# A change to a kernel

A Trainium2 kernel in raw Bass. Each change is traced through the code before it is run; then its result is given, and at the end why.

## The inputs

From the reference program:

~~~python
kernel_name = 'mk_decoder_preln_d4_seqx_r8_66ca7a'
~~~

The reference program's inputs, by name, type and shape:

~~~text
x: float32 [1, 1024, 128]
ctx_1024: float32 [1, 6404, 128]
mask_SxS_bc0: bool [1024, 1024]
mask_BxSxS2_if1: int32 [1, 1024, 6404]
mask_BxS2_bk0: bool [1, 6404]
mask_BxS2_if0: int32 [1, 6404]
L0_attn_Wq: float32 [128, 128]
L0_attn_Wk: float32 [32, 128]
L0_attn_Wv: float32 [32, 128]
L0_attn_Wp: float32 [128, 128]
L0_attn_q_gain: float32 [16]
L0_xattn_Wq: float32 [128, 128]
L0_xattn_Wk: float32 [128, 128]
L0_xattn_Wv: float32 [128, 128]
L0_xattn_hist_W: float32 [128, 256]
L0_xattn_hist_b: float32 [256]
L0_xattn_hist_ln_g: float32 [256]
L0_xattn_hist_ln_b: float32 [256]
L0_xattn_ctx_W1: float32 [256, 64]
L0_xattn_ctx_b1: float32 [64]
L0_xattn_ctx_W2: float32 [64, 1]
L0_xattn_ctx_b2: float32 [1]
L0_xattn_kg_W1: float32 [256, 128]
L0_xattn_kg_b1: float32 [128]
L0_xattn_kg_ln_g: float32 [128]
L0_xattn_kg_ln_b: float32 [128]
L0_xattn_kg_W2: float32 [128, 144]
L0_xattn_kg_b2: float32 [144]
L0_xattn_proj_W: float32 [128, 128]
L0_xattn_proj_b: float32 [128]
L0_ffn_Wg: float32 [128, 8]
L0_ffn_W1: float32 [8, 128, 256]
L0_ffn_W2: float32 [8, 256, 128]
L1_attn_time_decay: float32 [128]
L1_attn_time_first: float32 [128]
L1_attn_time_mix_k: float32 [1, 1, 128]
L1_attn_time_mix_v: float32 [1, 1, 128]
L1_attn_time_mix_r: float32 [1, 1, 128]
L1_attn_W_key: float32 [128, 128]
L1_attn_W_value: float32 [128, 128]
L1_attn_W_receptance: float32 [128, 128]
L1_attn_W_output: float32 [128, 128]
L1_xattn_Wq: float32 [128, 128]
L1_xattn_Wk: float32 [128, 128]
L1_xattn_Wv: float32 [128, 128]
L1_xattn_Wo: float32 [128, 128]
L1_xattn_bo: float32 [128]
L1_ffn_W1: float32 [128, 512]
L1_ffn_b1: float32 [512]
L1_ffn_W2: float32 [512, 128]
L1_ffn_b2: float32 [128]
L2_attn_w_qkv: float32 [384, 128]
L2_attn_w_out: float32 [128, 128]
L2_attn_b_out: float32 [128]
L2_attn_proj: float32 [8, 16, 128]
L2_xattn_q_w: float32 [128, 128]
L2_xattn_q_b: float32 [128]
L2_xattn_kv_w: float32 [128, 256]
L2_xattn_kv_b: float32 [256]
L2_xattn_proj_w: float32 [128, 128]
L2_xattn_proj_b: float32 [128]
L2_ffn_gate_w: bfloat16 [32, 128]
L2_ffn_bias: float32 [32]
L2_ffn_W1: bfloat16 [32, 128, 64]
L2_ffn_W3: bfloat16 [32, 128, 64]
L2_ffn_W2: bfloat16 [32, 64, 128]
L2_ffn_sw1: bfloat16 [64, 128]
L2_ffn_sw3: bfloat16 [64, 128]
L2_ffn_sw2: bfloat16 [128, 64]
L3_attn_Wq: float32 [4, 128, 128]
L3_attn_Wk: float32 [4, 128, 128]
L3_attn_Wv: float32 [4, 128, 128]
L3_attn_Wg: float32 [4, 128, 128]
L3_attn_Wo: float32 [4, 128, 128]
L3_attn_W1: float32 [4, 128, 256]
L3_attn_W2: float32 [4, 256, 128]
L3_attn_ln_scale: float32 [128]
L3_attn_ln_bias: float32 [128]
L3_attn_gn_scale: float32 [4, 128]
L3_attn_gn_bias: float32 [4, 128]
L3_xattn_Wk: float32 [128, 128]
L3_xattn_bk: float32 [128]
L3_xattn_Wv: float32 [128, 128]
L3_xattn_bv: float32 [128]
L3_xattn_Wq: float32 [128, 128]
L3_xattn_bq: float32 [128]
L3_xattn_Woff: float32 [80, 128]
L3_xattn_boff: float32 [80]
L3_xattn_Wo: float32 [128, 128]
L3_xattn_bo: float32 [128]
L3_ffn_W1: float32 [8, 128, 512]
L3_ffn_b1: float32 [8, 512]
L3_ffn_W2: float32 [8, 512, 128]
L3_ffn_b2: float32 [8, 128]
~~~

## The kernel

This version passes the check below. Parts that the changes do not touch are left out, as marked.

~~~python
from contextlib import ExitStack
import concourse.bass as bass
from concourse import mybir
P = 128
T = 1024
NT = T // P
D = 128
H = 16
HD = D // H
S = 6404
KT = (S + P - 1) // P
SP = KT * P
BANK = 512
NBANK = 8
# ... lines 15 to 25 left out
class InOrder:
    def __init__(self, eng, sem, base=0):
        self.eng, self.sem, self.base, self.n = eng, sem, base, 0
    def step(self, ins):
        ins.then_inc(self.sem, 1)
        self.n += 1
        self.eng.wait_ge(self.sem, self.base + self.n)
# ... lines 33 to 42 left out
    def sb(self, name, shape, dt=F32):
        return self.ctx.enter_context(self.nc.sbuf_tensor(self.unique(name), shape, dt))
    def sem(self, name):
        sem = self.nc.alloc_semaphore(self.unique(name))
        Stage.used.append(sem)
        return sem
# ... lines 49 to 58 left out
def bc(ap, shape):
    while ap.ndim < len(shape):
        ap = ap.unsqueeze(ap.ndim)
    return ap.to_broadcast(list(shape))
# ... lines 63 to 68 left out
    def sb(self, name, shape, dt=F32):
# ... lines 70 to 75 left out
def setup(k, need):
# ... lines 77 to 81 left out
    with Stage(nc) as s:
# ... lines 83 to 99 left out
        def _(sp):
# ... lines 101 to 103 left out
            for i, (n, r) in enumerate(sw):
                dst = wb_rows[0:r, wide[n], :] if n in wide else w_rows[0:r, i, :]
                sp.dma_start(dst, dr[n]).then_inc(loaded, 16)
# ... lines 107 to 111 left out
        def _(dve):
# ... lines 113 to 122 left out
            for i, (src, dst, r) in enumerate(pieces):
                dve.wait_ge(turned, i + 1)
                nc.vector.tensor_copy(dst, k.ps[0:src.shape[1], i % NBANK, 0:r]).then_inc(kept, 1)
        @block.tensor
        def _(pe):
# ... lines 128 to 130 left out
            for i, (src, dst, r) in enumerate(pieces):
                if i >= NBANK:
                    pe.wait_ge(kept, i - NBANK + 1)
                nc.tensor.transpose(k.ps[0:src.shape[1], i % NBANK, 0:r], src, k.ident[0:r, 0:r]).then_inc(turned, 1)
# ... lines 135 to 182 left out
def load(k, pairs):
    nc = k.nc
    with Stage(nc) as t:
# ... lines 186 to 188 left out
        def _(sp):
            with nc.allow_non_contiguous_dma("a few small vectors lie by partition"):
                for dst, src in pairs:
                    sp.dma_start(dst, src).then_inc(loaded, 16)
            sp.wait_ge(loaded, 16 * len(pairs))
def row(k, name, n, at=0):
    return k.dram[name][at:at + n].partition_broadcast(P)
def project(k, srcT, tiles, w, n, dst, bias=None, act=None):
# ... lines 197 to 199 left out
    with Stage(nc) as s:
# ... lines 201 to 213 left out
        def _(dve):
            for g, ts in enumerate(groups):
                dve.wait_ge(product, g + 1)
                src = k.ps[:, g % NBANK, 0:len(ts) * n].rearrange("p (t n) -> p t n", n=n)
                out = dst[:, ts[0]:ts[0] + len(ts), :]
                if bias is None:
                    nc.vector.tensor_copy(out, src).then_inc(kept, 1)
                else:
                    nc.vector.tensor_tensor(out, src, mid(bias, len(ts)), ALU.add).then_inc(kept, 1)
# ... lines 223 to 239 left out
def project_add(k, srcT, w, bias=None):
    nc = k.nc
    with Stage(nc) as s:
# ... lines 243 to 254 left out
        def _(dve):
            o = InOrder(dve, order)
            for b in range(2):
                part = k.x[:, 4 * b:4 * b + 4, :]
# ... lines 259 to 341 left out
def hash_ffn(k):
# ... lines 343 to 346 left out
    with Stage(nc) as s:
# ... lines 348 to 356 left out
        with Stage(nc) as g:
# ... lines 358 to 365 left out
            def _(dve):
# ... lines 367 to 381 left out
                o.step(nc.vector.tensor_tensor(eq[:], mid(k.iota[:, 0:E], NT), bc(a[:], [P, NT, E]), ALU.is_equal))
# ... lines 383 to 386 left out
def floor(o, nc, out, a, tmp):
    o.step(nc.vector.tensor_scalar(out[:], a[:], ROUND, -ROUND, ALU.add, ALU.add))
    o.step(nc.vector.tensor_tensor(tmp[:], out[:], a[:], ALU.is_gt))
    o.step(nc.vector.tensor_tensor(out[:], out[:], tmp[:], ALU.subtract))
def choice_ffn(k):
# ... lines 392 to 396 left out
    with Stage(nc) as s:
# ... lines 398 to 404 left out
        with Stage(nc) as g:
# ... lines 406 to 440 left out
            def _(dve):
                o = InOrder(dve, order)
# ... lines 443 to 445 left out
                nc.vector.tensor_tensor(cand[:], lg, bc(red[:], [P, NT, E]), ALU.subtract).then_inc(shifted, 1)
# ... lines 447 to 449 left out
                nc.vector.tensor_tensor(probs[:], probs[:], bc(red[:], [P, NT, E]), ALU.mult).then_inc(probs_ready, 1)
# ... lines 451 to 460 left out
                o.step(nc.vector.tensor_tensor(sel[:], sel[:], bc(red[:], [P, NT, E]), ALU.max))
# ... lines 462 to 465 left out
                o.step(nc.vector.tensor_tensor(cand[:], cand[:], bc(red[:], [P, NT, E]), ALU.is_equal))
# ... lines 467 to 469 left out
                o.step(nc.vector.tensor_tensor(cand[:], cand[:], bc(red[:], [P, NT, E]), ALU.is_equal))
# ... lines 471 to 479 left out
def time_mix_average(k, mixed):
    nc, dr = k.nc, k.dram
    with Stage(nc) as s:
# ... lines 483 to 487 left out
        rest = s.sb("rest", [P, 3])
# ... lines 489 to 529 left out
        def _(dve):
            o = InOrder(dve, order)
# ... lines 532 to 536 left out
            o.step(nc.vector.tensor_scalar(rest[:], col[:, 2:5], -1.0, 1.0, ALU.mult, ALU.add))
            for i in range(3):
                o.step(nc.vector.tensor_scalar(mixed[:, i, :], hs[:, 0:T], rest[:, i:i + 1], None, ALU.mult))
# ... lines 540 to 550 left out
            o.step(nc.vector.scalar_tensor_tensor(out=keep[:], in0=m[:, 0:T], scalar=decay[:, 1:2], in1=m[:, 1:T + 1],
                                                  op0=ALU.add, op1=ALU.subtract))
            nc.vector.tensor_tensor(new[:], kk, m[:, 1:T + 1], ALU.subtract).then_inc(to_power, 1)
            o.step(nc.vector.tensor_scalar(uk[:], kk, col[:, 1:2], None, ALU.add))
            o.step(nc.vector.tensor_tensor(top[:], uk[:], m[:, 0:T], ALU.max))
            o.step(nc.vector.tensor_tensor(c1[:], m[:, 0:T], top[:], ALU.subtract))
            nc.vector.tensor_tensor(c2[:], uk[:], top[:], ALU.subtract).then_inc(to_power, 1)
# ... lines 558 to 571 left out
def linear_attention(k):
# ... lines 573 to 575 left out
    with Stage(nc) as s:
# ... lines 577 to 611 left out
        with Stage(nc) as g:
# ... lines 613 to 622 left out
            scores = g.sem("scores")
            prod_ready = g.sem("prod_ready")
            sums = g.sem("sums")
# ... lines 626 to 628 left out
            def _(pe):
                for h in range(HH):
# ... lines 631 to 644 left out
                    last.then_inc(scores, 1)
# ... lines 646 to 651 left out
                    last.then_inc(sums, 1)
# ... lines 653 to 658 left out
            def _(dve):
                o = InOrder(dve, order)
                o.step(nc.vector.memset(v1[:], 1.0))
                o.step(nc.vector.tensor_copy(v1[:, :, :, 0:HW], v[:].rearrange("p t (h d) -> p t h d", h=HH)))
                for h in range(HH):
# ... lines 664 to 667 left out
                    if h >= 1:
                        dve.wait_ge(scores, h)
                    nc.vector.scalar_tensor_tensor(out=feat[:], in0=both, scalar=0.0, in1=low[:],
                                                   op0=ALU.max, op1=ALU.add).then_inc(feat_ready, 1)
                    dve.wait_ge(scores, h + 1)
                    if h >= 1:
                        dve.wait_ge(sums, h)
# ... lines 675 to 681 left out
                    dve.wait_ge(sums, h + 1)
# ... lines 683 to 685 left out
                    nc.vector.tensor_tensor(out[:, :, h * HW:(h + 1) * HW], acc[:, :, 0:HW], bc(z[:], [P, NT, HW]),
# ... lines 687 to 728 left out
def retention_layer(k, i, table, within, powers_in, blocks, head_of):
    nc, dr = k.nc, k.dram
    HH, HW = 8, 16
    with Stage(nc) as s:
# ... lines 733 to 743 left out
        with Stage(nc) as g:
# ... lines 745 to 757 left out
            scores = g.sem("scores")
            prod_ready = g.sem("prod_ready")
            sums = g.sem("sums")
# ... lines 761 to 767 left out
            def _(dve):
                o = InOrder(dve, order)
                cos, sin = (table[:, a].unsqueeze(2).to_broadcast([P, NT, HH, 8]) for a in range(2))
                for j in range(2):
                    src = qkvg[:, :, j * D:(j + 1) * D]
                    x1, x2 = half(src, 0), half(src, 1)
                    o.step(nc.vector.tensor_tensor(four(t1), x1, cos, ALU.mult))
                    o.step(nc.vector.tensor_tensor(four(t2), x2, sin, ALU.mult))
                    o.step(nc.vector.tensor_tensor(half(rot[:, j], 0), four(t1), four(t2), ALU.subtract if j == 0 else ALU.add))
# ... lines 777 to 780 left out
                    else:
                        o.step(nc.vector.tensor_tensor(half(rot[:, j], 1), four(t2), four(t1), ALU.subtract))
# ... lines 783 to 803 left out
                for t in range(NT):
                    dve.wait_ge(scores, t + 1)
                    if t >= 2:
                        dve.wait_ge(sums, t - 1)
                    nc.vector.tensor_tensor(prod[:, t % 2], k.ps[:, 2 * (t % 2):2 * (t % 2) + 2, :].rearrange("p a (h n) -> p (a h) n", n=P),
                                            within[:], ALU.mult).then_inc(prod_ready, 1)
                for b in range(2):
                    dve.wait_ge(sums, 4 * b + 4)
# ... lines 812 to 814 left out
            def _(pe):
# ... lines 816 to 826 left out
                def weigh(t):
# ... lines 828 to 832 left out
                    last.then_inc(scores, 1)
                def add_up(t):
# ... lines 835 to 842 left out
                    last.then_inc(sums, 1)
# ... lines 844 to 848 left out
        with Stage(nc) as g:
# ... lines 850 to 865 left out
            def _(dve):
                o = InOrder(dve, order)
                o.step(nc.vector.tensor_reduce(red[:], y, AX.X, ALU.add))
                o.step(nc.vector.tensor_scalar(red[:], red[:], 1.0 / HW, None, ALU.mult))
                o.step(nc.vector.tensor_tensor(y, y, bc(red[:], [P, NT * HH, HW]), ALU.subtract))
# ... lines 871 to 875 left out
                o.step(nc.vector.tensor_tensor(y, y, bc(red[:], [P, NT * HH, HW]), ALU.mult))
# ... lines 877 to 883 left out
def routed_ffn(k):
# ... lines 885 to 887 left out
    PAIRS = E // 2
    normalise(k)
    with Stage(nc) as s:
        gateT = s.sb("gateT", [E, T])
        spread = s.sb("spread", [E, PAIRS, P])
        wa = s.sb("wa", [P, E, F])
        wb = s.sb("wb", [P, E, F])
        wc = s.sb("wc", [P, PAIRS, D])
        with Stage(nc) as g:
            raw = g.sb("raw", [P, 3, E * F], BF16)
            before = g.sb("before", [P, P])
            bias = g.sb("bias", [P, E])
            load(k, [(raw[:, 0, :].rearrange("p (e f) -> p e f", e=E), dr["L2_ffn_W1"].rearrange("e d f -> d e f")),
                     (raw[:, 1, :].rearrange("p (e f) -> p e f", e=E), dr["L2_ffn_W3"].rearrange("e d f -> d e f")),
                     (raw[:, 2, :].rearrange("p (e d) -> p e d", d=D), dr["L2_ffn_W2"].rearrange("(q b) i d -> (b i) q d", b=2)),
                     (before[:], dr["c_before"]), (bias[:], row(k, "L2_ffn_bias", E)), (spread[:], dr["c_spread"])])
            scores = g.sb("scores", [P, NT, E])
            keys = g.sb("keys", [P, NT, E])
# ... lines 906 to 926 left out
            def _(pe):
# ... lines 928 to 932 left out
                nc.tensor.matmul(k.ps[:, 1, 0:NT * E], before[:], sel[:].rearrange("p t e -> p (t e)"), start=True,
# ... lines 934 to 944 left out
            def _(act):
                act.wait_ge(logits, 1)
                nc.scalar.activation(scores[:].rearrange("p t e -> p (t e)"), k.ps[:, 0, 0:NT * E], ACT.Sigmoid).then_inc(sig, 1)
            @block.vector
            def _(dve):
                o = InOrder(dve, order)
                dve.wait_ge(sig, 1)
                o.step(nc.vector.tensor_tensor(keys[:], scores[:], mid(bias[:], NT), ALU.add))
                for t in range(NT):
                    o.step(nc.vector.max(top8[:, t, :], keys[:, t, :]))
                    o.step(nc.vector.max_index(place[:, t, :], top8[:, t, :], keys[:, t, :]))
                o.step(nc.vector.tensor_copy(placef[:], place[:]))
                for j in range(TOP):
                    dst = sel if j == 0 else eq
                    o.step(nc.vector.tensor_tensor(dst[:], mid(k.iota[:, 0:E], NT), bc(placef[:, :, j], [P, NT, E]), ALU.is_equal))
# ... lines 960 to 965 left out
                o.step(nc.vector.tensor_tensor(scores[:], scores[:], sel[:], ALU.mult))
                o.step(nc.vector.tensor_reduce(red[:], scores[:], AX.X, ALU.add))
                o.step(nc.vector.tensor_scalar(red[:], red[:], 1e-12, None, ALU.max))
                o.step(nc.vector.reciprocal(red[:], red[:]))
                o.step(nc.vector.tensor_tensor(scores[:], scores[:], bc(red[:], [P, NT, E]), ALU.mult))
                dve.wait_ge(counts, 1)
                o.step(nc.vector.tensor_scalar(eq[:].rearrange("p t e -> p (t e)"), k.ps[:, 1, 0:NT * E], float(PLACES), None, ALU.is_lt))
                nc.vector.tensor_tensor(sel[:], scores[:], eq[:], ALU.mult).then_inc(gate_ready, 1)
                dve.wait_ge(turned, 1)
                o.step(nc.vector.tensor_copy(gateT[:], k.ps[0:E, 2:4, :].rearrange("p a b -> p (a b)")))
        with Stage(nc) as g:
# ... lines 977 to 987 left out
            def _(pe):
                def up_products(q):
                    if q >= 1:
                        pe.wait_ge(hid_ready, q)
                    m = P if q < PAIRS else F
                    for b in range(2):
                        ht = k.hT[:, b * BANK:(b + 1) * BANK]
                        a1 = wa[:, 2 * q:2 * q + 2, :] if q < PAIRS else k.wT["L2_ffn_sw1"][:]
                        a3 = wb[:, 2 * q:2 * q + 2, :] if q < PAIRS else k.wT["L2_ffn_sw3"][:]
                        nc.tensor.matmul(k.ps[0:m, b, :], a1, ht, start=True, stop=True)
                        last = nc.tensor.matmul(k.ps[0:m, 2 + b, :], a3, ht, start=True, stop=True)
                        if q < PAIRS:
                            last = nc.tensor.matmul(k.ps[:, 4 + b, :], spread[:, q, :], gateT[:, b * BANK:(b + 1) * BANK],
                                                    start=True, stop=True)
                    last.then_inc(up, 1)
                def down_product(q):
                    pe.wait_ge(hid_ready, q + 1)
                    for t in range(NT):
                        m = P if q < PAIRS else F
                        w = wc[:, q, :] if q < PAIRS else k.wT["L2_ffn_sw2"][:]
                        last = nc.tensor.matmul(k.ps[:, 6 + t // 4, (t % 4) * P:(t % 4 + 1) * P],
                                                hid[0:m, q % 2, t * P:(t + 1) * P], w, start=(q == 0 and t % 4 == 0), stop=(q == PAIRS),
                                                skip_group_check=True)
                    last.then_inc(used, 1)
                for q in range(PAIRS + 1):
# ... lines 1013 to 1015 left out
                down_product(PAIRS)
            @block.scalar
            def _(act):
                for q in range(PAIRS + 1):
                    m = P if q < PAIRS else F
# ... lines 1021 to 1025 left out
            def _(dve):
                for q in range(PAIRS + 1):
                    m = P if q < PAIRS else F
# ... lines 1029 to 1033 left out
                    if q < PAIRS:
# ... lines 1035 to 1038 left out
                o = InOrder(dve, order)
                for b in range(2):
                    part = k.x[:, 4 * b:4 * b + 4, :]
                    dve.wait_ge(used, PAIRS + 1)
                    o.step(nc.vector.tensor_tensor(part, part, k.ps[:, 6 + b, :].rearrange("p (t d) -> p t d", d=D), ALU.add))
PARTS = 6
ONE = PARTS * HD
SHIFT = ONE + 1
ROWS = SHIFT + 3
SLOT = 64
LOW8 = -57344.0
LOWER = 2.0 ** 14
BYTE8 = 251.0
STEP8 = 2.0 ** -8
PAIRS = H // 2
def attend(k, tiles, q, keys, values, out, key_mask=None, mask8=None):
    nc = k.nc
    n_keys = tiles * P
    kgroups = [range(a, min(a + 8, tiles)) for a in range(0, tiles, 8)]
    chunks = [(a, min(a + BANK, n_keys)) for a in range(0, n_keys, BANK)]
    NC, NG = len(chunks), len(kgroups)
# ... lines 1060 to 1070 stand in the diff
            for p in range(1, PAIRS):
                phase(p, p % 2)
            return
        with eng.Fori(0, PAIRS // 2 - 1) as i:
            phase(2 * i + 1, 1)
            phase(2 * i + 2, 0)
        phase(PAIRS - 1, 1)
    with Stage(nc) as s:
        kstack = s.sb("kstack", [P, tiles, 2, SLOT], BF16)
        qstack = s.sb("qstack", [P, 2, NT, 2, SLOT], BF16)
        kturned = s.sb("kturned", [P, 2, n_keys], BF16)
        qturned = s.sb("qturned", [P, 2, T], BF16)
        vstack = s.sb("vstack", [P, 2, tiles, 2, HD + 1])
        left = s.sb("left", [P, max(tiles, NT), 2, HD])
        probs = s.sb("probs", [P, 4, T])
        maxima = s.sb("maxima", [P, 2 * NT, NC])
        shift = s.sb("shift", [P, 2 * NT])
        shift_left = s.sb("shift_left", [P, 2 * NT])
        empty = s.sb("empty", [P, 2, 2 * NT])
        sums = s.sb("sums", [P, BANK])
# ... lines 1091 to 1096 stand in the diff
        ring_filled = s.sem("ring_filled")
        ring_free = s.sem("ring_free")
        dve_order = s.sem("dve_order")
        shift_ready = s.sem("shift_ready")
        scores_filled = s.sem("scores_filled")
        probs_ready = s.sem("probs_ready")
        unit_done = s.sem("unit_done")
        sums_taken = s.sem("sums_taken")
        block = s.block()
        def ring(j):
# ... lines 1107 to 1168 stand in the diff
                bank = ring(j)
                pe.wait_ge(ring_free, base + max(j - 2, 0)) if not (isinstance(base, int) and base + max(j - 2, 0) == 0) else None
                turned = k.ps[:, bank, :].bitcast(BF16)
                if item[0] == "keys":
                    if item[1] == 0:
                        pe.wait_ge(stacks_ready, pp + 1)
                    for m, t in enumerate(kgroups[item[1]]):
                        last = nc.tensor.transpose(turned[:, m * P:(m + 1) * P],
                                                   kstack[:, t].rearrange("p a r -> p (a r)"), k.ident16[:])
                elif item[0] == "queries":
                    if item[1] == 1:
                        pe.wait_ge(shift_ready, pp + 1)
                    for t in range(NT):
                        last = nc.tensor.transpose(turned[:, t * P:(t + 1) * P],
                                                   qstack[:, par, t].rearrange("p a r -> p (a r)"), k.ident16[:])
                elif item[0] == "chunk":
                    _, a, t, c = item
                    if (a, t, c) == (0, 0, 0):
                        pe.wait_ge(ring_free, base + j)
                    lo, hi = chunks[c]
                    rows = slice(a * SLOT, a * SLOT + SHIFT)
                    last = nc.tensor.matmul(k.ps[:, bank, 0:hi - lo], qturned[rows, par, t * P:(t + 1) * P],
                                            kturned[rows, par, lo:hi], start=True, stop=True)
                else:
                    pe.wait_ge(sums_taken, 4 * (pp + 1))
                    for m in range(4):
                        last = nc.tensor.transpose(k.ps[:, bank, m * P:(m + 1) * P], sums[:, m * P:(m + 1) * P], k.ident[:])
                last.then_inc(ring_filled, 1)
            def scores(p, par, n):
                t, a = divmod(n, 2)
                if n >= 2 or not (isinstance(p, int) and p == 0):
                    pe.wait_ge(probs_ready, 2 * tiles * p + n - 1)
                rows = slice(a * SLOT, a * SLOT + ROWS)
                for b in range(2):
                    last = nc.tensor.matmul(k.ps[:, 2 * (n % 2) + b, :], kturned[rows, par, t * P:(t + 1) * P],
                                            qturned[rows, par, b * BANK:(b + 1) * BANK], start=True,
                                            stop=(mask8 is None), skip_group_check=True)
                    if mask8 is not None:
                        for m in range(4):
                            last = nc.tensor.matmul(k.ps[:, 2 * (n % 2) + b, m * P:(m + 1) * P],
                                                    mask8[:, 4 * b + m, t * P:(t + 1) * P], k.lower[:],
                                                    start=False, stop=True, skip_group_check=True)
                last.then_inc(scores_filled, 1)
            def weigh(p, par, t):
                if t == 0:
                    pe.wait_ge(values_ready, p + 1)
                    if not (isinstance(p, int) and p == 0):
                        pe.wait_ge(sums_taken, 4 * p)
                pe.wait_ge(probs_ready, 2 * tiles * p + 2 * t + 2)
                for a in range(2):
                    for b in range(2):
                        at = 32 * (2 * a + b)
                        last = nc.tensor.matmul(k.ps[at:at + HD + 1, 4, :], vstack[:, par, t, a, :],
                                                probs[:, (2 * tiles * par + 2 * t + a) % 4, b * BANK:(b + 1) * BANK],
                                                start=(t == 0), stop=(t == tiles - 1), skip_group_check=True)
                last.then_inc(unit_done, 1)
            for j, item in enumerate(prepare):
# ... lines 1226 to 1248 stand in the diff
        def _(act):
            def phase(p, par):
                first = isinstance(p, int) and p == 0
                for n in range(2 * tiles):
                    act.wait_ge(scores_filled, 2 * tiles * p + n + 1)
                    if n >= 4 or not first:
                        act.wait_ge(unit_done, tiles * p + n // 2 - 1)
                    nc.scalar.activation(probs[:, (2 * tiles * par + n) % 4, :], score_buffer(n), ACT.Exp,
# ... lines 1257 to 1263 stand in the diff
        @block.vector
        def _(dve):
            def ring_item(o, item, pp, par, base, j):
                bank = ring(j)
                dve.wait_ge(ring_filled, base + j + 1)
                turned = k.ps[:, bank, :].bitcast(BF16)
                if item[0] == "keys":
                    ts = kgroups[item[1]]
                    last = nc.vector.tensor_copy(kturned[:, par, ts[0] * P:(ts[-1] + 1) * P], turned[:, 0:len(ts) * P])
                elif item[0] == "queries":
                    last = nc.vector.tensor_copy(qturned[:, par, :], turned)
                elif item[0] == "chunk":
                    _, a, t, c = item
                    lo, hi = chunks[c]
                    dst = maxima[:, a * NT + t, c:c + 1]
                    if mask8 is None:
                        last = nc.vector.tensor_reduce(dst, k.ps[:, bank, 0:hi - lo], AX.X, ALU.max)
                    else:
                        if j >= 4:
                            dve.wait_ge(ring_free, base + j - 3)
                        last = nc.vector.tensor_tensor_reduce(junk[:, j % 4, 0:hi - lo], k.ps[:, bank, 0:hi - lo],
                                                              mask8[:, t, lo:hi].bitcast(mybir.dt.uint8), 1.0, -3.0e38,
                                                              ALU.subtract, ALU.max, dst)
                else:
                    acc = k.ps[:, bank, :].rearrange("p (m a b r) -> p a b m r", m=4, a=2, b=2)
                    inv = inverse[:].rearrange("p (a b m) -> p a b m", a=2, b=2)
                    o.step(nc.vector.reciprocal(inv, acc[:, :, :, :, HD]))
                    for a in range(2):
                        last = nc.vector.tensor_tensor(out[:, :, bass.ds(16 * pp + 8 * a, 8)].rearrange("p (b m) d -> p b m d", b=2),
                                                       acc[:, a, :, :, 0:HD], bc(inv[:, a], [P, 2, 4, HD]), ALU.mult)
                        if a == 0:
                            o.step(last)
                last.then_inc(ring_free, 1)
                if item == prepare[-2]:
                    dve.wait_ge(ring_free, base + j + 1)
                    place_shift(o, par)
            def place_shift(o, par):
                o.step(nc.vector.tensor_reduce(shift[:], maxima[:], AX.X, ALU.max, negate=True))
                if mask8 is not None:
                    o.step(nc.vector.tensor_scalar(empty[:, 0], shift[:], BYTE8 / 2, None, ALU.is_gt))
                    o.step(nc.vector.tensor_scalar(empty[:, 1], empty[:, 0], -1.0, 1.0, ALU.mult, ALU.add))
                    o.step(nc.vector.tensor_tensor(shift[:], shift[:], empty[:, 1], ALU.mult))
                    o.step(nc.vector.scalar_tensor_tensor(out=shift[:], in0=empty[:, 0], scalar=-LOW8 * LOWER, in1=shift[:],
                                                          op0=ALU.mult, op1=ALU.add))
                parts = [qstack[:, par, :, :, SHIFT + i].rearrange("p t a -> p a t") for i in range(3)]
                whole = shift[:].rearrange("p (a t) -> p a t", a=2)
                rest = shift_left[:].rearrange("p (a t) -> p a t", a=2)
                o.step(nc.vector.tensor_copy(parts[0], whole))
                o.step(nc.vector.tensor_tensor(rest, whole, parts[0], ALU.subtract))
# ... lines 1313 to 1318 stand in the diff
                ring_item(o, item, 0, 0, 0, j)
            assert o.n == PREP, o.n
# ... lines 1321 to 1330 stand in the diff
            p = PAIRS - 1
            ring_item(InOrder(dve, dve_order, before(p, PREP, 2) + 2), ("sums",), p, 1, before(p, G, 1) + 1, 0)
def context_turned(k, s):
    nc = k.nc
    ctxT = s.sb("ctxT", [P, SP])
    full, rest = S // P, S % P
    groups = [range(a, min(a + 4, KT)) for a in range(0, KT, 4)]
    with Stage(nc) as g:
        rows = g.sb("rows", [P, KT, D])
        loaded = [g.sem(f"loaded{i}") for i in range(5)]
        zeroed = g.sem("zeroed")
        turned = g.sem("turned")
        kept = g.sem("kept")
        block = g.block()
        cuts = [0, 16, 32, full]
        @block.sync
        def _(sp):
            sp.wait_ge(zeroed, 1)
            sp.dma_start(rows[0:rest, full, :], k.dram["ctx_1024"][0, full * P:S]).then_inc(loaded[3], 16)
            for i in range(3):
# ... lines 1351 to 1389 left out
def masked_attention(k):
    nc, dr = k.nc, k.dram
    normalise(k)
    with Stage(nc) as s:
# ... lines 1394 to 1420 left out
        keys = s.sb("keys", [P, KT, D])
        values = s.sb("values", [P, KT, D])
        with Stage(nc) as g:
            ctxT = context_turned(k, g)
            project(k, ctxT, KT, k.wT["L1_xattn_Wk"][:], D, keys)
            project(k, ctxT, KT, k.wT["L1_xattn_Wv"][:], D, values)
        attend(k, KT, q, keys, values, out, ends[:], mask8)
        turn(k, out, outT)
        project_add(k, outT, k.wT["L1_xattn_Wo"][:], bo[:])
def cross_attention(k):
    nc, dr = k.nc, k.dram
    normalise(k)
    with Stage(nc) as s:
# ... lines 1434 to 1441 left out
        full, rest = S // P, S % P
# ... lines 1443 to 1447 left out
        load(k, [(maskb[:, 0:full], dr["mask_BxS2_bk0"][0, 0:full * P].rearrange("(t p) -> p t", p=P)),
                 (maskb[0:rest, full:full + 1], dr["mask_BxS2_bk0"][0, full * P:S].rearrange("(p a) -> p a", a=1))])
# ... lines 1450 to 1458 left out
        keys = s.sb("keys", [P, KT, D])
        values = s.sb("values", [P, KT, D])
        with Stage(nc) as g:
            ctxT = context_turned(k, g)
            project(k, ctxT, KT, wkv[:, 0:D], D, keys, bias[:, 1, :])
            project(k, ctxT, KT, wkv[:, D:2 * D], D, values, bias[:, 2, :])
        attend(k, KT, q, keys, values, out, ends[:])
        turn(k, out, k.hT)
        project_add(k, k.hT, wo[:], bias[:, 3, :])
def quantise(k, src, dstT, scale):
    nc = k.nc
    with Stage(nc) as s:
# ... lines 1471 to 1478 left out
        def _(dve):
            o = InOrder(dve, order)
            o.step(nc.vector.tensor_reduce(scale[:], src[:], AX.X, ALU.max, apply_absolute_value=True))
            o.step(nc.vector.tensor_scalar(scale[:], scale[:], 1e-8, 1.0 / 127.0, ALU.max, ALU.mult))
            o.step(nc.vector.reciprocal(inv[:], scale[:]))
            o.step(nc.vector.tensor_tensor(whole[:], src[:], bc(inv[:], [P, NT, D]), ALU.mult))
# ... lines 1485 to 1496 left out
def ternary_attention(k):
    nc, dr = k.nc, k.dram
    KVH = 4
    KVD = KVH * HD
# ... lines 1501 to 1503 left out
    with Stage(nc) as s:
# ... lines 1505 to 1512 left out
        keys = s.sb("keys", [P, NT, D])
        values = s.sb("values", [P, NT, D])
        out = s.sb("out", [P, NT, D])
        with Stage(nc) as g:
            rows = g.sb("rows", [P, 4, D])
            later = g.sb("later", [P, P])
# ... lines 1519 to 1523 left out
            spread = g.sem("spread")
# ... lines 1525 to 1529 left out
            def _(sp):
# ... lines 1531 to 1534 left out
                sp.dma_start(later[:], dr["c_before"]).then_inc(loaded, 16)
            @block.vector
            def _(dve):
                o = InOrder(dve, order)
# ... lines 1539 to 1541 left out
                for t in range(NT):
                    if t:
                        o.step(nc.vector.memset(bytes8[:, t, 0:t * P], 0))
                    o.step(nc.vector.tensor_scalar(bytes8[:, t, t * P:(t + 1) * P], later[:], BYTE8, None, ALU.mult))
# ... lines 1546 to 1552 left out
                dve.wait_ge(spread, 1)
# ... lines 1554 to 1567 left out
            def _(pe):
                pe.wait_ge(summed, 1)
                nc.tensor.matmul(k.ps[:, 0, 0:4], k.ones[:], total[:], start=True, stop=True).then_inc(spread, 1)
                pe.wait_ge(rounded, 1)
                at = 0
                for i, (n, r) in enumerate(names):
                    last = nc.tensor.transpose(k.ps[:, 1, at:at + r], rows[0:r, i, :], k.ident[0:r, 0:r])
                    at += r
                last.then_inc(turned, 1)
        quantise(k, k.h, intT, scale)
        with Stage(nc) as g:
# ... lines 1579 to 1600 left out
            def _(dve):
                o = InOrder(dve, order)
                dve.wait_ge(product, 1)
                acc = k.ps[:, 0:4, :].rearrange("p b (j n) -> p (b j) n", j=2)
                o.step(nc.vector.tensor_tensor(q[:], acc[:, :, 0:D], bc(scale[:], [P, NT, D]), ALU.mult))
                o.step(nc.vector.tensor_tensor(small[:], acc[:, :, D:N], bc(scale[:], [P, NT, 2 * KVD]), ALU.mult))
                o.step(nc.vector.tensor_scalar(q[:], q[:], alpha[:, 0:1], None, ALU.mult))
                for i in range(2):
                    part = small[:, :, i * KVD:(i + 1) * KVD]
                    o.step(nc.vector.tensor_scalar(part, part, alpha[:, 1 + i:2 + i], None, ALU.mult))
# ... lines 1611 to 1619 left out
                for src, heads, at, fac in ((q[:], H, 0, var[:, :, 0:H]), (kk, KVH, D, var[:, :, H:H + KVH])):
                    src4 = src.rearrange("p t (h d) -> p t h d", d=HD)
                    dst4 = turn1[:, :, at:at + heads * HD].rearrange("p t (h d) -> p t h d", d=HD)
# ... lines 1623 to 1631 left out
                    o.step(nc.vector.tensor_tensor(dst4[:, :, :, half:HD], u2, u1, ALU.subtract))
# ... lines 1633 to 1635 left out
                for h in range(KVH):
                    for dst, src in ((keys, turn1[:, :, D + h * HD:D + (h + 1) * HD]),
                                     (values, small[:, :, KVD + h * HD:KVD + (h + 1) * HD])):
                        o.step(nc.vector.tensor_copy(dst[:, :, h * rep * HD:(h + 1) * rep * HD].rearrange("p t (r d) -> p t r d", d=HD),
                                                     src.unsqueeze(2).to_broadcast([P, NT, rep, HD])))
        attend(k, NT, q, keys, values, out, None, mask8)
        quantise(k, out, intT, scale)
        with Stage(nc) as g:
# ... lines 1644 to 1653 left out
            def _(dve):
                o = InOrder(dve, order)
                dve.wait_ge(product, 1)
                acc = k.ps[:, 0:2, :].rearrange("p b (j n) -> p (b j) n", j=4)
                o.step(nc.vector.tensor_tensor(out[:], acc, bc(scale[:], [P, NT, D]), ALU.mult))
                o.step(nc.vector.tensor_scalar(out[:], out[:], alpha[:, 3:4], None, ALU.mult))
                o.step(nc.vector.tensor_tensor(k.x[:], k.x[:], out[:], ALU.add))
def context_kernels(k, kern):
# ... lines 1662 to 1664 left out
    with Stage(nc) as s:
# ... lines 1666 to 1688 left out
        with Stage(nc) as g:
# ... lines 1690 to 1700 left out
            def _(dve):
                o = InOrder(dve, order)
                o.step(nc.vector.tensor_reduce(red[:], eh[:], AX.X, ALU.add))
                o.step(nc.vector.tensor_scalar(red[:], red[:], 1.0 / C, None, ALU.mult))
                nc.vector.tensor_tensor(eh[:], eh[:], bc(red[:], full), ALU.subtract).then_inc(centred, 1)
# ... lines 1706 to 1710 left out
                o.step(nc.vector.tensor_tensor(eh[:], eh[:], bc(red[:], full), ALU.mult))
# ... lines 1712 to 1722 left out
        with Stage(nc) as g:
# ... lines 1724 to 1760 left out
            def _(dve):
# ... lines 1762 to 1764 left out
                o = InOrder(dve, order)
# ... lines 1766 to 1768 left out
        with Stage(nc) as g:
# ... lines 1770 to 1787 left out
            def _(dve):
                o = InOrder(dve, order)
# ... lines 1790 to 1803 left out
                o.step(nc.vector.tensor_scalar(z[:], z[:], st[:, 1:2], None, ALU.subtract))
# ... lines 1805 to 1818 left out
                nc.vector.tensor_tensor(by_head, by_head, bc(red[:], [1, H, 9]), ALU.subtract).then_inc(to_act, 1)
# ... lines 1820 to 1822 left out
                nc.vector.tensor_tensor(by_head, by_head, bc(red[:], [1, H, 9]), ALU.mult).then_inc(to_pe, 1)
# ... lines 1824 to 1933 left out
def planes(k, qz, kT, v, kern, shifts, head8, keep, lose, out, WIN, NW):
    nc = k.nc
    with Stage(nc) as s:
# ... lines 1937 to 1943 left out
        cleared = s.sem("cleared")
# ... lines 1945 to 1947 left out
        scores = s.sem("scores")
# ... lines 1949 to 1955 left out
        sums = s.sem("sums")
# ... lines 1957 to 1962 left out
        def heads(eng, head, straight=False):
# ... lines 1964 to 1969 left out
            with eng.Fori(1, H // 2 - 1) as i:
# ... lines 1971 to 1974 left out
        def back(h, w, n):
            return (w - n) % NW, -1 if w < n else 0, not (isinstance(h, int) and h == 0 and w < n)
        @block.tensor
        def _(pe):
            def score(h, par, w, u):
# ... lines 1980 to 1982 left out
                if not (isinstance(u, int) and u == 0):
# ... lines 1984 to 1987 left out
                last.then_inc(scores, 1)
            def mix(par, w, u):
                nr, no = rows(w)
                pe.wait_ge(masked, u + 1)
                if not (isinstance(u, int) and u == 0):
# ... lines 1993 to 1999 left out
            def turn_powers(w, u):
                nr, no = rows(w)
                pe.wait_ge(powers, u + 1)
                if not (isinstance(u, int) and u == 0):
# ... lines 2004 to 2008 left out
            def weigh(h, w, u):
# ... lines 2010 to 2016 left out
                last.then_inc(sums, 1)
# ... lines 2018 to 2048 left out
        def _(dve):
            def prepare(h, par):
# ... lines 2051 to 2073 left out
            def keep_turned(w, u):
                nr, no = rows(w)
                dve.wait_ge(turned, u + 1)
                if not (isinstance(u, int) and u < 3):
                    dve.wait_ge(sums, u - 2)
                nc.vector.tensor_copy(powerT[:, w % 3, :, 0:no], two(4).rearrange("p (t n) -> p t n", n=P)[:, :, 0:no]).then_inc(turned_kept, 1)
            def finish(h, w, u):
                nr, no = rows(w)
                dve.wait_ge(sums, u + 1)
# ... lines 2083 to 2086 left out
            nc.vector.memset(plane[:, :, 0:1], 0.0).then_inc(cleared, 1)
            nc.vector.memset(plane[:, :, T + 1:T + 2], 0.0).then_inc(cleared, 1)
            dve.wait_ge(cleared, 2)
            prepare(0, 0)
            def head(h, par):
                for w in range(NW):
                    u = h * NW + w
                    nr, no = rows(w)
                    dve.wait_ge(scores, u + 1)
# ... lines 2096 to 2116 left out
def deformable_attention(k):
# ... lines 2118 to 2124 left out
    with Stage(nc) as s:
# ... lines 2126 to 2130 left out
        with Stage(nc) as g:
# ... lines 2132 to 2150 left out
            with Stage(nc) as f:
# ... lines 2152 to 2165 left out
                def _(dve):
                    both = bias[:].rearrange("p c (h d) -> p h c d", h=H)
                    for t in range(KT):
# ... lines 2169 to 2171 left out
                        for nb in range(2):
                            src = k.ps[:, 2 * (t % 4) + nb, 0:2 * D].rearrange("p (c h d) -> p h c d", c=2, h=H)
                            nc.vector.tensor_tensor(lines[:, t % 3, :, nb], src, both, ALU.add).then_inc(line_ready, 1)
                @block.sync
                def _(sp):
# ... lines 2177 to 2183 left out
                    def part(r, a):
                        return table[r:r + 1, :].rearrange("p (h a r) -> p h a r", h=H, a=2)[:, :, a, :]
                    for dst, src in ((table[0:1, :], zero[:]), (table[S + 2:S + 3, :], zero[:]), (part(1, 0), half), (part(S + 1, 1), half)):
                        sp.dma_start(dst, src).then_inc(stored[0], 16)
                    sp.wait_ge(stored[0], 16 * ((KT + 2) // 3 + 4))
        with Stage(nc) as g:
# ... lines 2190 to 2199 left out
            full, rest = S // P, S % P
# ... lines 2201 to 2207 left out
            with Stage(nc) as f:
# ... lines 2209 to 2212 left out
                spread = f.sem("spread")
                block = f.block()
                @block.tensor
                def _(pe):
                    pe.wait_ge(counted, 1)
                    nc.tensor.matmul(k.ps[:, 0, 0:1], k.ones[:], few[:, 0:1], start=True, stop=True).then_inc(spread, 1)
                @block.vector
                def _(dve):
# ... lines 2221 to 2223 left out
                    dve.wait_ge(spread, 1)
# ... lines 2225 to 2247 left out
def sampled_attention(k, qp, index, frac, table, NK, LINE):
# ... lines 2249 to 2251 left out
    with Stage(nc) as s:
# ... lines 2253 to 2266 left out
        def _(pool):
            for t in range(NT):
                if t >= 2:
                    pool.wait_ge(used, t - 1)
                for j in range(HK):
                    nc.gpsimd.indirect_dma_start(line[:, t % 2, j, :], None, lines_of,
                                                 bass.IndirectOffsetOnAxis(ap=index[:, t, j:j + 1], axis=0)).then_inc(gathered[t % 2], 16)
# ... lines 2274 to 2279 left out
        def _(dve):
            o = InOrder(dve, order)
            by_head = score[:].rearrange("p (h j) -> p h j", h=H)
            for t in range(NT):
# ... lines 2284 to 2286 left out
                nc.vector.tensor_tensor(far[:], line[:, t % 2, :, 2 * HD:LINE], bc(frac[:, 1, t, :], full), ALU.mult).then_inc(used, 1)
# ... lines 2288 to 2295 left out
                nc.vector.tensor_tensor(by_head, by_head, bc(red[:], [P, H, NK]), ALU.subtract).then_inc(shifted, 1)
# ... lines 2297 to 2381 left out
~~~

## The check

Each version is built for the chip and then run in the instruction-level simulator with its race detector on. The run must end, and the outputs must be finite and agree with the reference within bounds. A version can fail by a data race, a semaphore race, a deadlock, NaN or inf, wrong values, a read of memory that it has not written, or a refusal by the build. The simulator fills memory that was never written with NaN and refuses most reads of bytes that still belong to an earlier tile. The race detector takes semaphore waits and drains, with what follows from them, as order. Queue order serves between TensorE's matmuls and transposes, except in the row-tile case below; on another engine it does not order a compute instruction's write after an earlier compute instruction's read, whatever the distance. It also counts as data races, when nothing orders them, two engines on one PSUM bank and 32-partition quadrant, reads included; two matmuls from different row tiles of one tiling mode into one bank and quadrant; and two Pool instructions in which different Q7 cores both read or both write the same 16 partitions, the cores being counted from each operand's start partition. A wait on an engine's compute instruction covers its earlier compute instructions. Most reads of SBUF or PSUM bytes last written under another tensor's name are refused, padding included.

## Change 1, to the kernel above

~~~diff
--- before.py
+++ after.py
@@ -1060,11 +1060,18 @@
     prepare = ([("keys", g) for g in range(NG)] + [("queries", 0)] +
                [("chunk", a, t, c) for a in range(2) for t in range(NT) for c in range(NC)] + [("queries", 1)])
     G = len(prepare)
+    FILL = 3 * tiles if tiles <= 2 * NT else 3 * (tiles - 4)
     STEPS = 6 + (4 if mask8 is not None else 0)
     def before(p, a, b):
         if isinstance(p, int) and p == 0:
             return a
         return 2 * a + (p - 1) * (a + b)
+    def items_of(p, par):
+        first, last = isinstance(p, int) and p == 0, isinstance(p, int) and p == PAIRS - 1
+        items = [] if last else [(item, p + 1, 1 - par) for item in prepare]
+        return items if first else items[:NG] + [(("sums",), p - 1, 1 - par)] + items[NG:]
+    def sums_place(p):
+        return 0 if isinstance(p, int) and p == PAIRS - 1 else NG
     def phases(eng, phase, straight=False):
         phase(0, 0)
         if straight:
@@ -1091,6 +1098,7 @@
         inverse = s.sb("inverse", [P, 2 * NT])
         junk = s.sb("junk", [P, 4, BANK], BF16)
         cleared = s.sem("cleared")
+        first_order = s.sem("first_order")
         pool_order = s.sem("pool_order")
         stacks_ready = s.sem("stacks_ready")
         values_ready = s.sem("values_ready")
@@ -1107,62 +1115,47 @@
             return 5 + j % 3
         def score_buffer(n):
             return k.ps[:, 2 * (n % 2):2 * (n % 2) + 2, :].rearrange("p a b -> p (a b)")
+        N_CLEAR = 6 + (key_mask is not None)
+        def split(e, o, src, stack, first, second, third, last_step=None):
+            rest = left[:, 0:src.shape[1]]
+            def slot(i):
+                return stack[:, :, :, i * HD:(i + 1) * HD]
+            o.step(e.tensor_copy(slot(first[0]), src))
+            o.step(e.tensor_tensor(rest, src, slot(first[0]), ALU.subtract))
+            o.step(e.tensor_copy(slot(second[0]), rest))
+            o.step(e.tensor_tensor(rest, rest, slot(second[0]), ALU.subtract))
+            o.step(e.tensor_copy(slot(third[0]), rest))
+            copies = [(slot(i), slot(part[0])) for part in (first, second, third) for i in part[1:]]
+            for dst, src2 in copies[:-1]:
+                o.step(e.tensor_copy(dst, src2))
+            return copies[-1]
+        per_pair = 2 * 8 - 1
+        def stacks(eng, e, o, pp, par):
+            src = keys[:, :, 16 * pp:16 * pp + 16].rearrange("p t (a d) -> p t a d", a=2)
+            dst, last = split(e, o, src, kstack, (0, 1, 2), (3, 4), (5,))
+            o.step(e.tensor_copy(dst, last))
+            src = q[:, :, 16 * pp:16 * pp + 16].rearrange("p t (a d) -> p t a d", a=2)
+            dst, last = split(e, o, src, qstack[:, par], (0, 3, 5), (1, 4), (2,))
+            e.tensor_copy(dst, last).then_inc(stacks_ready, 1)
+            eng.wait_ge(stacks_ready, pp + 1)
         @block.gpsimd
         def _(pool):
-            nc.gpsimd.memset(kstack[:], 0.0).then_inc(cleared, 1)
-            nc.gpsimd.memset(qstack[:], 0.0).then_inc(cleared, 1)
-            nc.gpsimd.memset(vstack[:], 1.0).then_inc(cleared, 1)
-            nc.gpsimd.memset(sums[:], 0.0).then_inc(cleared, 1)
-            pool.wait_ge(cleared, 4)
-            nc.gpsimd.memset(kstack[:, :, :, SHIFT:ROWS], 1.0).then_inc(cleared, 1)
-            nc.gpsimd.memset(qstack[:, :, :, :, ONE:ONE + 1], 1.0).then_inc(cleared, 1)
-            n_clear = 6
-            if key_mask is not None:
-                nc.gpsimd.tensor_copy(kstack[:, :, :, ONE], bc(key_mask, [P, tiles, 2])).then_inc(cleared, 1)
-                n_clear = 7
-            pool.wait_ge(cleared, n_clear)
-            def split(o, src, stack, first, second, third, last_step=None):
-                rest = left[:, 0:src.shape[1]]
-                def slot(i):
-                    return stack[:, :, :, i * HD:(i + 1) * HD]
-                o.step(nc.gpsimd.tensor_copy(slot(first[0]), src))
-                o.step(nc.gpsimd.tensor_tensor(rest, src, slot(first[0]), ALU.subtract))
-                o.step(nc.gpsimd.tensor_copy(slot(second[0]), rest))
-                o.step(nc.gpsimd.tensor_tensor(rest, rest, slot(second[0]), ALU.subtract))
-                o.step(nc.gpsimd.tensor_copy(slot(third[0]), rest))
-                copies = [(slot(i), slot(part[0])) for part in (first, second, third) for i in part[1:]]
-                for dst, src2 in copies[:-1]:
-                    o.step(nc.gpsimd.tensor_copy(dst, src2))
-                return copies[-1]
-            per_pair = 2 * 8 - 1
-            def stacks(pp, par):
-                o = InOrder(pool, pool_order, pp * per_pair)
-                src = keys[:, :, bass.ds(16 * pp, 16)].rearrange("p t (a d) -> p t a d", a=2)
-                dst, last = split(o, src, kstack, (0, 1, 2), (3, 4), (5,))
-                o.step(nc.gpsimd.tensor_copy(dst, last))
-                src = q[:, :, bass.ds(16 * pp, 16)].rearrange("p t (a d) -> p t a d", a=2)
-                dst, last = split(o, src, qstack[:, par], (0, 3, 5), (1, 4), (2,))
-                nc.gpsimd.tensor_copy(dst, last).then_inc(stacks_ready, 1)
-                pool.wait_ge(stacks_ready, pp + 1)
+            pool.wait_ge(cleared, N_CLEAR)
             def value_stack(pp, par):
-                src = values[:, :, bass.ds(16 * pp, 16)].rearrange("p t (a d) -> p t a d", a=2)
+                src = values[:, :, 16 * pp:16 * pp + 16].rearrange("p t (a d) -> p t a d", a=2)
                 nc.gpsimd.tensor_copy(vstack[:, par, :, :, 0:HD], src).then_inc(values_ready, 1)
+            def stacks_of(pp):
+                stacks(pool, nc.gpsimd, InOrder(pool, pool_order, (pp - 1) * per_pair), pp, pp % 2)
             value_stack(0, 0)
-            stacks(0, 0)
             value_stack(1, 1)
             pool.wait_ge(ring_filled, NG)
-            stacks(1, 1)
-            pool.wait_ge(unit_done, tiles)
-            value_stack(2, 0)
-            pool.wait_ge(ring_filled, G + NG)
-            stacks(2, 0)
-            def later(pp, par):
-                pool.wait_ge(ring_filled, before(pp - 2, G, 1) + 1 + NG)
-                stacks(pp, par)
+            pool.wait_ge(stacks_ready, 1)
+            stacks_of(1)
+            for pp in range(2, PAIRS):
+                pool.wait_ge(ring_filled, before(pp - 2, G, 1) + NG)
+                stacks_of(pp)
                 pool.wait_ge(unit_done, (pp - 1) * tiles)
-                value_stack(pp, par)
-            for pp in range(3, PAIRS):
-                later(pp, pp % 2)
+                value_stack(pp, pp % 2)
         @block.tensor
         def _(pe):
             def ring_item(item, pp, par, base, j):
@@ -1226,23 +1219,36 @@
                 ring_item(item, 0, 0, 0, j)
             def phase(p, par):
                 base = before(p, G, 1)
-                alone = isinstance(p, int)
-                items = [] if alone and p == 0 else [(("sums",), p - 1, 1 - par)]
-                if not (alone and p == PAIRS - 1):
-                    items += [(item, p + 1, 1 - par) for item in prepare]
-                pe.wait_ge(ring_free, base)
-                scores(p, par, 0)
-                scores(p, par, 1)
-                at = 0
-                for t in range(tiles):
-                    upto = len(items) * (t + 1) // tiles
+                items = items_of(p, par)
+                last_phase = isinstance(p, int) and p == PAIRS - 1
+                spread = items if last_phase else items[:-1]
+                at, third = 0, 0
+                def some_items():
+                    nonlocal at, third
+                    third += 1
+                    upto = min(len(spread), -(-len(spread) * third // FILL))
                     for j in range(at, upto):
                         ring_item(items[j][0], items[j][1], items[j][2], base, j)
                     at = upto
-                    if t + 1 < tiles:
+                for t in range(tiles):
+                    more = t + 1 < tiles
+                    some_items()
+                    if more:
                         scores(p, par, 2 * t + 2)
+                    some_items()
+                    if more:
                         scores(p, par, 2 * t + 3)
+                    some_items()
+                    if t == tiles - 2 and not last_phase:
+                        ring_item(items[-1][0], items[-1][1], items[-1][2], base, len(items) - 1)
+                    if not more and not last_phase:
+                        pe.wait_ge(ring_free, base + len(items))
+                        scores(p + 1, 1 - par, 0)
+                        scores(p + 1, 1 - par, 1)
                     weigh(p, par, t)
+            pe.wait_ge(ring_free, G)
+            scores(0, 0, 0)
+            scores(0, 0, 1)
             phases(pe, phase)
             ring_item(("sums",), PAIRS - 1, 1, before(PAIRS - 1, G, 1) + 1, 0)
         @block.scalar
@@ -1257,7 +1263,7 @@
                                          scale=(1.0 if mask8 is None else 1.0 / STEP8)).then_inc(probs_ready, 1)
                 act.wait_ge(unit_done, tiles * (p + 1))
                 if not first:
-                    act.wait_ge(ring_filled, before(p, G, 1) + 1)
+                    act.wait_ge(ring_filled, before(p, G, 1) + sums_place(p) + 1)
                 for j in range(4):
                     nc.scalar.copy(sums[32 * j:32 * j + HD + 1, :], k.ps[32 * j:32 * j + HD + 1, 4, :]).then_inc(sums_taken, 1)
             phases(act, phase)
@@ -1313,6 +1319,17 @@
                 o.step(nc.vector.tensor_copy(parts[1], rest))
                 o.step(nc.vector.tensor_tensor(rest, rest, parts[1], ALU.subtract))
                 nc.vector.tensor_copy(parts[2], rest).then_inc(shift_ready, 1)
+            nc.vector.memset(kstack[:], 0.0).then_inc(cleared, 1)
+            nc.vector.memset(qstack[:], 0.0).then_inc(cleared, 1)
+            nc.vector.memset(vstack[:], 1.0).then_inc(cleared, 1)
+            nc.vector.memset(sums[:], 0.0).then_inc(cleared, 1)
+            dve.wait_ge(cleared, 4)
+            nc.vector.memset(kstack[:, :, :, SHIFT:ROWS], 1.0).then_inc(cleared, 1)
+            nc.vector.memset(qstack[:, :, :, :, ONE:ONE + 1], 1.0).then_inc(cleared, 1)
+            if key_mask is not None:
+                nc.vector.tensor_copy(kstack[:, :, :, ONE], bc(key_mask, [P, tiles, 2])).then_inc(cleared, 1)
+            dve.wait_ge(cleared, N_CLEAR)
+            stacks(dve, nc.vector, InOrder(dve, first_order), 0, 0)
             PREP = STEPS - 1
             o = InOrder(dve, dve_order)
             for j, item in enumerate(prepare):
@@ -1321,10 +1338,7 @@
             def phase(p, par):
                 base = before(p, G, 1)
                 o = InOrder(dve, dve_order, before(p, PREP, 2))
-                alone = isinstance(p, int)
-                items = [] if alone and p == 0 else [(("sums",), p - 1, 1 - par)]
-                if not (alone and p == PAIRS - 1):
-                    items += [(item, p + 1, 1 - par) for item in prepare]
+                items = items_of(p, par)
                 for j, (item, pp, pr) in enumerate(items):
                     ring_item(o, item, pp, pr, base, j)
             phases(dve, phase, mask8 is not None)
~~~

### Trace

1. The diff, hunk by hunk:
 - Hunk 1 adds `FILL`, `items_of` and `sums_place`. The ("sums",) item moves from index 0 to index NG.
 - Hunk 2 adds semaphore `first_order`.
 - Hunk 3 moves the clears of kstack, qstack, vstack and sums, plus `stacks` for pair 0, from Pool to DVE. The Pool waits are rebuilt for pairs 1 to 7.
 - Hunk 4 rewrites PE `phase`. Items are issued in thirds of a tile step, the last item at `t == tiles - 2`, and the next phase's first two scores before the last `weigh`. These touch banks 0-3 and ring banks 5-7.
 - Hunk 5 changes the ACT wait on `ring_filled`.
 - Hunk 6 holds the DVE clears and the split of pair 0.
 - Hunk 7 makes DVE use `items_of`.

2. Clears. DVE issues four memsets, waits `cleared` 4, issues two more (and the key_mask copy when given), then waits N_CLEAR = 6 or 7. Only DVE increments `cleared`. Pool starts with `pool.wait_ge(cleared, N_CLEAR)`, so its vstack copies follow the memsets. PE reads vstack behind `values_ready`, which chains through that wait. The ACT writes of `sums` wait `unit_done`, which comes later again. The operands are SBUF copies and subtracts, legal on DVE. These bytes are ordered.

3. Does the shared scratch `left` race between DVE (pair 0) and Pool (pair 1)? Pool waits `ring_filled` NG and `stacks_ready` 1. DVE raises `stacks_ready` with its last copy, after stepped instructions. `pool_order` starts at (1-1)*15 = 0 for pair 1, and a split pair has 15 stepped instructions: 5 + 3 copies less the last, plus the last, then the q half without its final one. That is 5+2+1 = 8, then 5+2 = 7, total 15. The count agrees.

4. Pool against PE for kstack. Pair 2 waits before(0)+NG = G+NG, when phase 0's keys items for pair 1 have been transposed. Pair 3 waits 2G+NG, pair 7 waits before(5)+NG. The keys items now sit at indices 0..NG-1, so dropping the old +1 is right. `value_stack(pp)` waits `(pp-1)*tiles`, the end of phase pp-2, the last reader of that half of vstack.

5. Sums. PE transposes `sums` of phase p-1 at index NG of phase p. ACT waits before(p)+NG+1 before overwriting. For p = 7 `items_of` gives [sums] alone, `sums_place` gives 0, and the wait is base+1. PE and DVE both take the same list, and the DVE order counts stay 2 then PREP per phase. That place holds.

6. Early scores. `scores(p+1, 1-par, 0)` waits probs_ready 2*tiles*(p+1)-1, which covers exp n = 2*tiles-2, the last user of banks 0 and 1. The next one waits for n = 2*tiles-1. That exp needs unit_done tiles*p + tiles-2, and weigh 0..tiles-2 are already issued. Bank 4 is protected, since weigh(p+1, 0) waits sums_taken 4*(p+1). kturned and qturned of the next pair are covered by `pe.wait_ge(ring_free, base + len(items))`. No cycle arises from these, provided all items have been issued by then.

7. Have they? First the long case, tiles = KT = 51. FILL = 3*(51-4) = 141. In iteration t the third call gives third = 3(t+1). At t = 49, third = 150, above 141, so `min` yields len(spread). NG = 7 and chunks = 13 (6528/512 = 12.75), so G = 7+1+208+1 = 217. All 216 spread items in phase 0 are issued before items[-1] goes out. This works for masked and cross attention.

8. Now the short case: `attend(k, NT, q, keys, values, out, None, mask8)` in ternary_attention, tiles = 8. The test `tiles <= 2 * NT` is 8 <= 16, so FILL = 24. NG = 1, NC = 2, G = 1+1+2*8*2+1 = 35. In phase 0 `items` has 35 entries and `spread` 34.
 - t = 0: third 1, 2, 3 give upto 2, 3, 5.
 - t = 3: third = 12 gives upto 17.
 - t = 6 (= tiles-2): third = 21, `-(-34*21//24)` = -(-714//24) = 30.
 - t = 7: third = 24 would give 34.

9. At t = 6, then, items 0..29 are issued and 30..33 are not. The next lines run: `if t == tiles - 2 and not last_phase: ring_item(items[-1][0], ..., base, len(items) - 1)`, with j = 34. Inside, `pe.wait_ge(ring_free, base + max(j - 2, 0))` asks for base+32, base = G = 35, so 67.

10. Who can raise `ring_free` to 67? Only DVE, once per item, after `dve.wait_ge(ring_filled, base + j + 1)`. PE has filled base+30 = 65 items, so DVE frees up to 65 and then waits for ring_filled 66, item 30. PE would issue item 30 only at t = 7, behind its own blocked wait. No other instruction increments `ring_free`. A second block stands behind the first: ("queries", 1) waits `shift_ready` 2, which DVE raises only after the last chunk, item 33, still unissued.

11. Could some builder detail avoid this? The PE stream is in program order, and the wait is made unconditionally, since base + 32 is not 0. Phase 0 is a plain integer phase, so no loop register changes the numbers. Timing has no part in it.

12. Weighing. Data order in steps 2 to 6 closes on explicit waits, and the new DVE instructions have legal operands. The long calls, tiles = 51, have their items finished in time. The short call deadlocks on every schedule, with PE at ring_free 67 while the count rests at 65 and DVE at ring_filled 66. Lines of ternary_attention around the call are left out, but the call itself is printed with tiles NT. The forecast is a hang in that layer's attention, with no earlier fault found.

Verdict before the run: it deadlocks (chance of passing: 3 in 100).

### Result

The version deadlocked.

~~~text
DeadlockException: Deadlock detected!
simulate(): machine quiescent with 21 timeline(s) still parked — deadlock:
  core 0 I-1136: parked on SemWait { wait: SyncWait { sync_type: semaphore, id: 126, ant_name: Some("ring_free_1"), wait_mode: sem_ge_imm, wait_value: Some(67), wait_reg: None }, receive_overhead_ns: 12 }
  core 0 I-2314: parked on SemWait { wait: SyncWait { sync_type: semaphore, id: 131, ant_name: Some("unit_done_1"), wait_mode: sem_ge_imm, wait_value: Some(8), wait_reg: None }, receive_overhead_ns: 8 }
  core 0 I-2854: parked on SemWait { wait: SyncWait { sync_type: semaphore, id: 125, ant_name: Some("ring_filled_1"), wait_mode: sem_ge_imm, wait_value: Some(66), wait_reg: None }, receive_overhead_ns: 11 }
  core 0 I-3672: parked on SemWait { wait: SyncWait { sync_type: semaphore, id: 97, ant_name: Some("barrier_Pool_Activation_PE_DVE_SP_release"), wait_mode: sem_ge_imm, wait_value: Some(1), wait_reg: None }, receive_overhead_ns: 0 }
  core 0 I-584: parked on SemWait { wait: SyncWait { sync_type: semaphore, id: 131, ant_name: Some("unit_done_1"), wait_mode: sem_ge_imm, wait_value: Some(8), wait_reg: None }, receive_overhead_ns: 35 }
[cut]
~~~

## Trying a fix

Steps 8 to 10 found this fault: `ring_free_1` parked at 67 is PE's base+32, and `ring_filled_1` at 66 is DVE waiting for item 30. The short branch's `FILL = 3 * tiles` must become `3 * (tiles - 1)`, because the last item goes out at `t == tiles - 2`.

~~~diff
--- before.py
+++ after.py
@@ -1061,5 +1061,5 @@
                [("chunk", a, t, c) for a in range(2) for t in range(NT) for c in range(NC)] + [("queries", 1)])
     G = len(prepare)
-    FILL = 3 * tiles if tiles <= 2 * NT else 3 * (tiles - 4)
+    FILL = 3 * (tiles - 1) if tiles <= 2 * NT else 3 * (tiles - 4)
     STEPS = 6 + (4 if mask8 is not None else 0)
     def before(p, a, b):
~~~

With tiles = 8, FILL is 21, and the third call at t = 6 reaches third = 21: all 34 spread items of phase 0, or 35 of phases 1 to 6, precede the last one. DVE can then raise `shift_ready` and free the ring. The long branch is unchanged. The remaining risk is a race or deadlock in later short phases that the hang hid; their waits on `sums_taken`, `probs_ready` and `stacks_ready` close when recounted. Chance of passing: 90 in 100.

The patched version passed the check.

The run confirms that the short call no longer hangs and that nothing behind the hang fails the check; the patched version was not run on a chip. The patch cures the fault and adds no wait. It gives up only the short call's spread over t = 7, where `some_items` now issues nothing. Another place was the condition for `items[-1]`: by the code it could go out at the last t, once all of `spread` is issued, so `FILL` did not have to change; that was not run.

## Why change 1 failed

The rule that decides the case comes from the code: PE runs in program order, so `items[-1]` may go out only once all of `spread` is issued, because its waits need DVE to work through the earlier items. Before the change one list was issued in order by `len(items) * (t + 1) // tiles`, so no item could overtake another. A chip would hang as well.

The trace in hindsight. The forecast was right. Steps 8 to 10 decided it, and step 10's second block also holds on recounting: `shift_ready` 2 follows item 33, which the patched version issues first. Step 12 notes left-out lines around the short call, but the message's values fit G = 35 and tiles = 8.

To carry over. When a change spreads queued items over loop steps and issues the last one, whose waits need the earlier ones, at a fixed step, compute for every call's size how many are out by that step. A short call may miss items that a long call has finished.
